# A change to a kernel

A Trainium2 kernel in raw Bass. Each change is traced through the code before it is run; then its result is given, and at the end why.

## The inputs

From the reference program:

~~~python
kernel_name = 'mk_flamingo_gated_d1_seqx_r4_4a05f3'
~~~

The reference program's inputs, by name, type and shape:

~~~text
x: float32 [16, 100, 256]
ctx_1024: float32 [16, 361, 256]
g_xattn: float32 [1]
g_ffn: float32 [1]
L0_xattn_Wq: float32 [256, 256]
L0_xattn_bq: float32 [256]
L0_xattn_Wk: float32 [256, 256]
L0_xattn_bk: float32 [256]
L0_xattn_Wv: float32 [256, 256]
L0_xattn_bv: float32 [256]
L0_xattn_Wh: float32 [256, 256]
L0_xattn_bh: float32 [256]
L0_ffn_norm_w: float32 [256]
L0_ffn_w1: float32 [1024, 256]
L0_ffn_w3: float32 [1024, 256]
L0_ffn_w2: float32 [256, 1024]
L0_ffn_gate_w: float32 [8, 256]
L0_ffn_a1: float32 [8, 16, 256]
L0_ffn_b1: float32 [8, 1024, 16]
L0_ffn_a3: float32 [8, 16, 256]
L0_ffn_b3: float32 [8, 1024, 16]
L0_ffn_a2: float32 [8, 16, 1024]
L0_ffn_b2: float32 [8, 256, 16]
~~~

## The kernel

This version passes the check below. Parts that the changes do not touch are left out, as marked.

~~~python
from contextlib import ExitStack
import concourse.bass as bass
from concourse import mybir
ALU = mybir.AluOpType
ACT = mybir.ActivationFunctionType
F32 = mybir.dt.float32
F32R = mybir.dt.float32r
U32 = mybir.dt.uint32
I32 = mybir.dt.int32
AX = mybir.AxisListType
B, S, D = 16, 100, 256
T, TP = 361, 362
H, DH = 16, 16
KT = D // 128
NQ = 4
T0 = [0, 121, 241]
TW = [121, 120, 120]
NT = len(T0)
UN = NQ * NT
VW = DH + 1
CS = 4 * S
# ... lines 22 to 28 left out
def program(nc, x, ctxT, g_x, g_f, wqT, bq, wkT, bk, wvT, bv, whT, bh,
            norm_w, w1T, w3T, w2T, agT, b1T, b3T, a2T, b2T, out):
    es = ExitStack()
    with es:
        sb = lambda n, s, d=F32: es.enter_context(nc.sbuf_tensor(n, s, d))
        sem = lambda n: es.enter_context(nc.semaphore(n))
        o_dram = nc.dram_tensor("o_dram", [B, H * S, DH], F32, kind="Internal").ap()
        v_dram = nc.dram_tensor("v_dram", [H * S, DH], F32, kind="Internal").ap()
        q_dram = nc.dram_tensor("q_dram", [2, 128, NC, 4 * KT * S], F32, kind="Internal").ap()
        xs = sb("xs", [S, B, D])
        ident = sb("ident", [128, 128])
# ... lines 40 to 78 left out
        sba = lambda n, s, d=F32: mid.enter_context(nc.sbuf_tensor(n, s, d))
        wst = sba("wst", [128, 2, KT, D])
        wkv = sba("wkv", [128, 2, 2, KT, D], F32R)
        craw = sba("craw", [128, 2, KT, TP])
        cth = sba("cth", [128, 2, 2, KT, TP], F32R)
        KS, QS = [None] * 3, [None] * 3
        KS[1] = sba("KS1", [97, 4, KT, TP], F32R)
        QS[1] = sba("QS1", [97, 4, 2, KT, S], F32R)
        kn = sba("kn", [128, 2, 2, KT, TP], F32R)
        for n in (2, 0):
            KS[n] = sba(f"KS{n}", [97, 4, KT, TP], F32R)
            QS[n] = sba(f"QS{n}", [97, 4, 2, KT, S], F32R)
        va = sba("va", [121, 3, NT, H, VW])
        pt = sba("pt", [121, UN, CS])
        wh = sba("wh", [128, KT, D])
        bqs = sba("bqs", [128, KT])
        bks = sba("bks", [128, KT])
# ... lines 96 to 102 stand in the diff
        xr = sba("xr", [S, D])
        ot = sba("ot", [128, KT, S])
        mid.close()
        w1h, w3h, b1h, b3h, a2h = [sb(n + "h", sh, F32R) for n, sh in shapes[0:5]]
        w2h = sb("w2h", [128, FT, D], F32R)
        agh = sb("agh", [128, KT, E_ + 2 * ER], F32R)
        tth, ttl, uth, utl, mk, wbT = [[None] * 2 for _ in range(6)]
        tth[0] = sb("tth0", [128, KT, CS], F32R)
        ttl[0] = sb("ttl0", [128, KT, CS], F32R)
# ... lines 112 to 127 left out
        with ExitStack() as half:
            zt = half.enter_context(nc.sbuf_tensor("zt", [ER, 2, CS], F32))
# ... lines 130 to 132 left out
        wbT[1] = sb("wbT1", [128, 2, CS])
        uth[1] = sb("uth1", [ER, 4, CS], F32R)
        utl[1] = sb("utl1", [ER, 4, CS], F32R)
        ps = [es.enter_context(nc.psum_tensor(f"bank{i}", [128, 512], F32)) for i in range(8)]
        pS, pT, pO, pP = ps[0:2], ps[2:5], ps[5], ps[6:8]
        pY, pU, pZ = ps[0:2], ps[2:4], ps[4:6]
        later = NC - 1
        bG = [ps[6]] + [ps[6]] * later
        bU = [(ps[1], ps[0])] + [(ps[7], ps[6])] * later
# ... lines 142 to 148 stand in the diff
        lo_f, hi_f = slice(0, FT // 2), slice(FT // 2, FT)
        pieces = [(ag[:], agh[:], agl[:])]
        for cs, fs in ((lo_half, lo_f), (hi_half, hi_f)):
# ... lines 152 to 158 stand in the diff
                 "pe_u a_uh d_ul pe_ix d_mk p_md pe_w a_wb d_u0 p_u1 pe_h1 pe_h3 a_sil d_hb d_aw a_awh p_awl d_aws a_sh p_sl "
                 "pe_z d_zt d_zm pe_fy pe_b2 a_fo d_fo pe_out f_out").split()
        m = {n: sem("s_" + n) for n in names}
        QD = 6 * 16
        kst = [[sem(f"s_kst{i}_{g}") for g in range(4)] for i in range(3)]
        klst = [[sem(f"s_klst{i}_{g}") for g in range(4)] for i in range(3)]
        q_first = sem("s_q_first")
        x_half = sem("s_x_half")
        ones_in = sem("s_ones_in")
# ... lines 168 to 172 left out
        ctx_sw = [sem(f"s_ctx_sw{i}") for i in range(2)]
# ... lines 174 to 176 left out
        def wait(eng, name, value):
            s = m[name] if isinstance(name, str) else name
            if isinstance(value, int) and value <= 0:
                return
            eng.wait_ge(s, value)
        STEPS = range(-2, B + 2)
        has_k = lambda i: 0 <= i + 2 < B
        has_s = lambda i: 0 <= i + 1 < B
        has_c = lambda i: 0 <= i + 3 < B
        has_u = lambda i: 0 <= i < B
        has_o = lambda i: 0 <= i - 1 < B
        has_y = lambda i: 0 <= i - 1 <= B
        @block.sync
        def _(sp):
# ... lines 191 to 193 left out
            sp.dma_start(wq[:], wqT).then_inc(m["wq_in"], 16)
            sp.dma_start(bqs[:], bq).then_inc(m["wq_in"], 16)
# ... lines 196 to 199 left out
            sp.wait_ge(m["ones"], 1)
# ... lines 201 to 207 left out
            def body(i):
                if i == -2:
# ... lines 210 to 214 left out
                    sp.wait_ge(m["zero"], 3)
                    sp.wait_ge(q_first, 32)
                    src = q_dram[0].rearrange("(g o p) c s -> o p g c s", g=4, o=2)
                    for row in (0, 64):
                        for odd in range(2):
                            sp.dma_start(QS[0][row + DH * odd:row + DH * odd + DH, :, odd, :, :].rearrange("p g j s -> p g (j s)").bitcast(F32),
# ... lines 221 to 226 left out
                if i == -1:
# ... lines 228 to 235 left out
                    sp.dma_start(v_dram.rearrange("(h s) d -> h s d", h=H), spread(bv.rearrange("(h o d) -> h o d", h=H, o=1), 1, S)).then_inc(m["w_in"], 16)
                    sp.dma_start(wh[:], whT).then_inc(m["w_in"], 16)
                if has_o(i):
                    wait(sp, "dve_on", i)
                    sp.dma_start(o_dram[i - 1].rearrange("(h s) d -> s h d", h=H), on[:]).then_inc(m["xo"], 16)
                if has_k(i) and i >= 0:
                    wait(sp, "pe_st", i * UN)
                    sp.wait_ge(m["pe_s"], i * H + H)
                    sp.wait_ge(m["act_kh"], KT * (i + 3))
                    k_stack(i + 2, 0)
                if has_k(i) and i >= 0:
                    for g in range(1, 4):
                        k_stack(i + 2, g)
                if i == 0:
                    sp.wait_ge(m["w_in"], 2 * 16)
                    sp.dma_start(xr[:], v_dram.rearrange("(r c) d -> r (c d)", c=H)).then_inc(m["xi"], 16)
                if has_o(i):
                    wait(sp, "xo", 16 * i)
                    wait(sp, "pe_onT", i)
                    sp.dma_start(xr[:], o_dram[i - 1].rearrange("(r c) d -> r (c d)", c=H)).then_inc(m["xi"], 16)
# ... lines 256 to 262 left out
        def _(pool):
            nc.gpsimd.memset(ident[:], 0.0).then_inc(m["ident_ok"], 1)
            pool.wait_ge(m["ident_ok"], 1)
            nc.gpsimd.affine_select(out=ident[:], in_=ident[:], compare_op=ALU.not_equal, fill=1.0, base=0,
                                    pattern=[[-1, 128]], channel_multiplier=1).then_inc(m["ident_ok"], 1)
            nc.gpsimd.iota(erow_i[:], pattern=[[0, 1]], base=0, channel_multiplier=1).then_inc(m["iota_ok"], 1)
            for n in range(3):
                nc.gpsimd.memset(QS[n][:].bitcast(F32), 0.0).then_inc(m["zero"], 1)
# ... lines 271 to 273 left out
            def ctx_low(b):
                if b == 1:
                    pool.wait_ge(m["ctx_ha"], 1)
                else:
                    pool.wait_ge(m["ctx_h"], b if b else 1)
                nc.gpsimd.tensor_tensor(cth[:, b % 2, 1], craw[:, b % 2], cth[:, b % 2, 0].bitcast(F32), ALU.subtract).then_inc(m["ctx_l"], 1)
            def q_load(b, row, hl):
                src = q_dram[hl].rearrange("(g o p) c s -> o p g c s", g=4, o=2)[:, :, :, b // 4, b % 4 * KT * S:(b % 4 + 1) * KT * S]
                for odd in range(2):
                    pool.dma_start(QS[b % 3][row + DH * odd:row + DH * odd + DH, :, odd, :, :].rearrange("p g j s -> p g (j s)").bitcast(F32),
                                   src[odd]).then_inc(qst[b % 3], 16)
            def ctx_load(b):
                wait(pool, "ctx_l", b - 1)
                pool.dma_start(craw[:, b % 2, :, 0:T], ctxT[b]).then_inc(ctx_sw[b % 2], 16)
# ... lines 288 to 303 left out
            pool.wait_ge(m["zero"], 3)
            pool.wait_ge(q_first, 32)
            src = q_dram[1].rearrange("(g o p) c s -> o p g c s", g=4, o=2)
            for odd in range(2):
                pool.dma_start(QS[0][32 + DH * odd:32 + DH * odd + DH, :, odd, :, :].rearrange("p g j s -> p g (j s)").bitcast(F32),
# ... lines 309 to 312 left out
            def body(i):
# ... lines 314 to 317 left out
                if i >= -1 and has_k(i):
                    wait(pool, "pe_st", i * UN)
# ... lines 320 to 323 left out
                if 2 <= i < B:
                    pool.wait_ge(m["xn_ok"], B - 2)
                    pool.wait_ge(m["tbh_ok"], 1)
                    for b in range(i - 2, B if i == B - 1 else i - 1):
                        nc.gpsimd.tensor_tensor(xs[:, b, :], xs[:, b, :], tbh[:], ALU.add).then_inc(m["xb_ok"], 1)
                if i >= 0 and has_k(i):
                    wait(pool, "pe_st", i * UN)
                    wait(pool, "pe_s", i * H + H)
                    k_stack_low(i + 2)
                if i >= -1 and has_c(i):
# ... lines 334 to 336 left out
                if i == -1:
                    pool.dma_start(bhs[:], spread(bh.rearrange("(o d) -> o d", o=1), 0, S)).then_inc(m["sm_in"], 16)
                    pool.dma_start(gx[:], spread(g_x.rearrange("(o d) -> o d", o=1), 0, 128)).then_inc(m["sm_in"], 16)
                    pool.dma_start(gf[:], spread(g_f.rearrange("(o d) -> o d", o=1), 0, 128)).then_inc(m["sm_in"], 16)
                    pool.dma_start(nw[:], norm_w).then_inc(m["sm_in"], 16)
# ... lines 342 to 393 left out
        def _(act):
            act.dma_start(xs[:, 2:4, :], x[2:4].rearrange("b s d -> s b d")).then_inc(x_half, 16)
            act.dma_start(wst[:, 0], wkT).then_inc(m["wk_in"], 16)
            act.dma_start(craw[:, 0, :, 0:T], ctxT[0]).then_inc(ctx_in[0], 16)
            act.dma_start(bks[:], bk).then_inc(m["wk_in"], 16)
            act.dma_start(wst[:, 1], wvT).then_inc(m["wv_in"], 16)
            act.dma_start(craw[:, 1, :, 0:T], ctxT[1]).then_inc(ctx_in[1], 16)
            def high_w(w):
                wait(act, ("wk_in", "wv_in")[w], (32, 16)[w])
                nc.scalar.activation(wkv[:, w, 0], wst[:, w], ACT.Copy).then_inc(m["wkv_h"], 1)
            def ctx_high():
# ... lines 405 to 410 stand in the diff
                                     (pT[2], pO)[n % 2][:, 0:2 * KT * S].rearrange("p (b k s) -> p b k s", b=2, k=KT),
                                     ACT.Copy).then_inc(m["xnT_ok"], 1)
            def q_high(c, j):
                act.wait_ge(m["q_mm"], c * KT + j + 1)
                wait(act, q_out[c % 2], 32 * (c // 2))
                if c == 2:
                    act.wait_ge(q_first, 32)
                nc.scalar.activation(qn[:, c % 2, 0, :, j, :], pT[j][:, 0:CS].rearrange("p (b s) -> p b s", b=4), ACT.Identity, bias=bqs[:, j:j + 1]).then_inc(m["q_h"], 1)
            def q_store(c):
# ... lines 420 to 422 left out
            def k_high(b, j):
                act.wait_ge(m["pe_k"], KT * b + j + 1)
                if j == 0 and b > 1:
                    for g in range(4):
                        wait(act, kst[(b - 2) % 3][g], stacked(32, b - 2, (b - 2) % 3))
                nc.scalar.activation(kn[:, b % 2, 0, j, :], pP[(1, 0)[j]][:, 0:TP], ACT.Identity,
                                     bias=bks[:, j:j + 1]).then_inc(m["act_kh"], 1)
            def v_out(b, t):
                bank = (pS[0], pS[1], pT[2])[t] if b == 0 else pP[1] if b == 1 and t == 1 else pP[0]
                act.wait_ge(m["pe_v"], NT * b + t + 1)
# ... lines 433 to 449 stand in the diff
                act.wait_ge(m["pe_st"], n + 1)
                wait(act, "pe_pv", n - UN + 1)
                nc.scalar.activation(pt[0:TW[t], u, :], pT[u % 3][0:TW[t], 0:CS], ACT.Exp,
                                     scale=float(DH) ** -0.5).then_inc(m["act_e"], 1)
            def normed(c):
                act.wait_ge(m["xnT_t"], 2 * c - 2)
                act.wait_ge(m["nmr_ok"], 3)
                act.wait_ge(m["xn_ok"], 6)
                for b in range(4 * c, 4 * c + 4):
                    nc.scalar.activation(xn[:, b % 8, :], xs[:, b, :], ACT.Identity, bias=nmr[:, b:b + 1],
                                         scale=rstd[:, b:b + 1]).then_inc(m["xn_ok"], 1)
            def rooted(n, b0, b1):
                act.wait_ge(m["st3"], n + 1)
                nc.scalar.activation(rstd[:, b0:b1], rv[:, b0:b1], ACT.Sqrt).then_inc(m["rstd_ok"], 1)
            rooted(0, 0, 4)
            act.wait_ge(m["nmr_ok"], 1)
            for b in range(2, 4):
                nc.scalar.activation(xn[:, b, :], xs[:, b, :], ACT.Identity, bias=nmr[:, b:b + 1], scale=rstd[:, b:b + 1]).then_inc(m["xn1_ok"], 1)
# ... lines 468 to 471 left out
            act.wait_ge(m["wq_in"], 32)
# ... lines 473 to 477 left out
            act.wait_ge(m["va_ok"], 1)
# ... lines 479 to 483 left out
            ctx_high()
            q_high(1, 0)
            q_high(1, 1)
            rooted(2, 8, B)
            k_high(1, 0)
            k_high(1, 1)
            normed(2)
            turned(4)
            turned(5)
# ... lines 493 to 498 stand in the diff
            turned(6)
            turned(7)
            nc.scalar.activation(warm_e[:], nmr[:, 0:1], ACT.Exp).then_inc(m["exp_ok"], 1)
            q_high(3, 0)
            q_high(3, 1)
            v_out(1, 2)
            def w_high(p):
                whole_w, high, low = pieces[p]
                if p == 0:
                    act.wait_ge(m["fw_in"], 11 * 16)
                    act.wait_ge(m["pe_v"], NT * B)
                    act.wait_ge(m["pe_st"], (B - 2) * UN)
                nc.scalar.activation(high, whole_w, ACT.Copy).then_inc(m["a_w"], 1)
# ... lines 512 to 516 left out
            def tokens_high(n, j):
                act.wait_ge(m["pe_t1"], 2 * n + j + 1)
                if n == 0:
                    act.wait_ge(m["pe_st"], (B - 2) * UN)
                bank = pX[n][j]
                nc.scalar.activation(tth[n % 2][:, j], bank[:, 0:CS], ACT.Copy, scale=nw[:, j:j + 1]).then_inc(m["a_tth"], 1)
# ... lines 523 to 525 left out
            def u_high(n, a):
                act.wait_ge(m["pe_u"], 2 * n + a + 1)
                nc.scalar.activation(uTh[:, a], bU[n][a][:, 0:CS], ACT.Copy).then_inc(m["a_uh"], 1)
            def weight_rows(n):
                act.wait_ge(m["pe_w"], n + 1)
                for slot in range(2):
                    nc.scalar.activation(wbT[n % 2][:, slot], bW[n][slot][:, 0:CS], ACT.Copy).then_inc(m["a_wb"], 1)
# ... lines 533 to 537 left out
            def slot_high(g, slot):
                act.wait_ge(m["d_aw"], 2 * g + slot + 1)
                wait(act, "pe_z", g - 1)
                nc.scalar.activation(awh[:, g % 2, slot], hb[:, slot], ACT.Copy).then_inc(m["a_awh"], 1)
            def sum_high(g):
                act.wait_ge(m["d_aws"], g + 1)
                wait(act, "pe_fy", g - 1)
                nc.scalar.activation(awsh[:, g % 2], aws[:], ACT.Copy).then_inc(m["a_sh"], 1)
            def out_half(c):
                act.wait_ge(m["pe_b2"], 2 * c + 1)
                nc.scalar.activation(fo[:, 0], pY[0][:, 0:CS], ACT.Copy).then_inc(m["a_fo"], 1)
            def body(i):
                b = i + 2
                if has_o(i):
# ... lines 552 to 558 stand in the diff
                expo(i, 1)
                if has_k(i):
                    k_high(b, 1)
                expo(i, 2)
                if i == B - 2:
                    w_high(0)
                expo(i, 3)
                expo(i, 4)
                expo(i, 5)
                if has_k(i):
                    wait(act, "pe_pv", i * UN)
                    v_out(b, 0)
# ... lines 571 to 591 stand in the diff
                    nc.scalar.activation(tgx[:], gx[:], ACT.Tanh).then_inc(m["tg_ok"], 1)
                    nc.scalar.activation(tgf[:], gf[:], ACT.Tanh).then_inc(m["tgf_ok"], 1)
                if i == 1:
                    q_store(3)
                if i == B - 3:
                    for k in range(4):
                        normed_x(0, k)
                if i == B - 2:
# ... lines 600 to 612 stand in the diff
                expo(i, 5)
                u_high(0, 0)
                u_high(0, 1)
                expo(i, 6)
                expo(i, 7)
                expo(i, 8)
                halves_of_weight(0)
                w_high(5)
                expo(i, 9)
# ... lines 622 to 627 left out
            act.wait_ge(m["pe_pv"], B * UN)
            act.wait_ge(m["pe_oT"], B - 1)
            nc.scalar.activation(osb[:].rearrange("p q s -> p (q s)"), pO[:, 0:CS], ACT.Copy).then_inc(m["act_o"], 1)
# ... lines 631 to 659 left out
        def _(dve):
            nc.vector.memset(va[:, :, :, :, DH:VW], 1.0).then_inc(m["va_ok"], 1)
            nc.vector.memset(craw[:, :, :, T:TP], 0.0).then_inc(m["craw_ok"], 1)
            nc.vector.memset(KS[0][96:97].bitcast(F32), 1.0).then_inc(m["ones"], 1)
            def ctx_high(b):
                if b == 0:
                    dve.wait_ge(ctx_in[0], 16)
                else:
                    dve.wait_ge(ctx_sw[b % 2], 16 * (b // 2))
                    dve.wait_ge(m["pe_v"], NT * (b - 1))
                nc.vector.tensor_copy(cth[:, b % 2, 0], craw[:, b % 2]).then_inc(m["ctx_h"], 1)
            def stat(c):
                dve.wait_ge(x_in[c], 16)
                for b in range(4 * c, 4 * c + 4):
                    if b == 2:
                        dve.wait_ge(x_half, 16)
                    nc.vector.bn_stats(stats[:, b, :], xs[:, b, :]).then_inc(m["st0"], 1)
            def spread_of(n, b0, b1):
                dve.wait_ge(m["st0"], b1)
                for b in range(b0, b1):
                    nc.vector.bn_aggr(mv[:, b, :], stats[:, b, :]).then_inc(m["st1"], 1)
                dve.wait_ge(m["st1"], b1)
                nc.vector.tensor_scalar(rv[:, b0:b1], mv[:, b0:b1, 1], LN_EPS, None, ALU.add).then_inc(m["st2"], 1)
                dve.wait_ge(m["st2"], n + 1)
                nc.vector.reciprocal(rv[:, b0:b1], rv[:, b0:b1]).then_inc(m["st3"], 1)
            def shift_of(n, b0, b1):
                dve.wait_ge(m["rstd_ok"], n + 1)
                nc.vector.scalar_tensor_tensor(nmr[:, b0:b1], mv[:, b0:b1, 0], -1.0, rstd[:, b0:b1], ALU.mult, ALU.mult).then_inc(m["nmr_ok"], 1)
                dve.wait_ge(m["nmr_ok"], n + 1)
            def normed(b0, b1):
                for b in range(b0, b1):
                    nc.vector.tensor_scalar(xn[:, b % 8, :], xs[:, b, :], rstd[:, b:b + 1], nmr[:, b:b + 1],
                                            ALU.mult, ALU.add).then_inc(m["xn_ok"], 1)
# ... lines 693 to 697 left out
            def k_low(b, j):
# ... lines 699 to 702 left out
                nc.vector.scalar_tensor_tensor(kn[:, b % 2, 1, j, :], pP[(1, 0)[j]][:, 0:TP], bks[:, j:j + 1],
# ... lines 704 to 750 left out
            def weights_of_two(n):
                dve.wait_ge(m["a_th"], n + 1)
                for slot, half in ((0, 0.5), (1, -0.5)):
                    nc.vector.tensor_scalar(pk[:, 2 + slot], th[:], half, 0.5, ALU.mult, ALU.add).then_inc(m["d_wk"], 1)
# ... lines 755 to 796 left out
            def added(c, pair):
                dve.wait_ge(m["pe_out"], 2 * c + pair + 1)
                xb = xs[:, 4 * c + 2 * pair:4 * c + 2 * pair + 2, :].rearrange("p b d -> p (b d)")
                nc.vector.scalar_tensor_tensor(xb, ps[6 + pair][0:S, 0:2 * D], tgf[0:S, :], xb, ALU.mult, ALU.add).then_inc(m["f_out"], 1)
            def shares(i):
                dve.wait_ge(m["pe_oT"], i)
                o3 = pP[1][0:S, :].rearrange("p (h c) -> p h c", c=32)
                nc.vector.reciprocal(rz[:].rearrange("p (h o) -> p h o", o=1), o3[:, :, DH:VW]).then_inc(m["dve_rz"], 1)
            def quotient(i):
                o3 = pP[1][0:S, :].rearrange("p (h c) -> p h c", c=32)
                dve.wait_ge(m["dve_rz"], i)
                wait(dve, "xo", 16 * (i - 1))
                nc.vector.tensor_tensor(on[:], o3[:, :, 0:DH], spread(rz[:].rearrange("p (h o) -> p h o", o=1), 2, DH),
                                        ALU.mult).then_inc(m["dve_on"], 1)
            def turned_o(i):
                dve.wait_ge(m["pe_onT"], i)
                nc.vector.tensor_copy(ot[:].rearrange("p k s -> p (k s)"), pP[1][:, 0:KT * S]).then_inc(m["dve_ot"], 1)
            def first_sum(i):
                dve.wait_ge(m["pe_y"], i)
                wait(dve, "xb_ok", i - 1)
                nc.vector.scalar_tensor_tensor(xs[:, i - 2, :], pP[1][0:S, 0:D], tgx[0:S, :], xs[:, i - 2, :],
                                               ALU.mult, ALU.add).then_inc(m["dve_x1"], 1)
# ... lines 819 to 826 stand in the diff
            nc.vector.tensor_scalar(erow_s[:], erow_i[:], 4, None, ALU.logical_shift_right).then_inc(m["erow_s"], 1)
            dve.wait_ge(m["erow_s"], 1)
            nc.vector.tensor_copy(erow[:], erow_s[:]).then_inc(m["erow_ok"], 1)
            dve.wait_ge(m["erow_ok"], 1)
            stat(0)
            spread_of(0, 0, 4)
            shift_of(0, 0, 4)
            normed(0, 2)
            ctx_high(0)
            stat(1)
            dve.wait_ge(m["wq_in"], 32)
# ... lines 838 to 851 left out
            head(0, 0)
            head(0, 1)
            spread_of(2, 8, B)
            head(0, 2)
            head(0, 3)
            shift_of(2, 8, B)
            k_low(1, 0)
            head(0, 4)
            head(0, 5)
            k_low(1, 1)
            head(0, 6)
            head(0, 7)
            q_low(2, 0)
            head(0, 8)
            q_low(2, 1)
            head(0, 9)
            ctx_high(2)
            head(0, 10)
            head(0, 11)
            head(0, 12)
            q_low(3, 0)
            head(0, 13)
            q_low(3, 1)
            head(0, 14)
            head(0, 15)
            def body(i):
                b = i + 2
                head(i + 1, 0)
# ... lines 880 to 894 stand in the diff
                head(i + 1, 8)
                if i == B - 2:
                    tokens_low(0, 0)
                head(i + 1, 9)
                head(i + 1, 10)
                head(i + 1, 11)
                if has_y(i):
                    turned_o(i)
                head(i + 1, 12)
# ... lines 904 to 911 stand in the diff
                    dve.wait_ge(m["pe_y"], 1)
                    dve.wait_ge(m["tg_ok"], 1)
                    nc.vector.tensor_tensor(bhs[:], pP[1][0:S, 0:D], bhs[:], ALU.add).then_inc(m["bh_ok"], 1)
                    dve.wait_ge(m["bh_ok"], 1)
                    nc.vector.tensor_scalar(tbh[:], bhs[:], tgx[0:S, :], None, ALU.mult).then_inc(m["tbh_ok"], 1)
                elif has_y(i):
                    first_sum(i)
                if 0 <= i - 3 < 11:
# ... lines 920 to 998 left out
        def _(pe):
            mm = nc.tensor.matmul
            pe.wait_ge(m["ident_ok"], 2)
            def turn(n):
                if n == 1:
                    pe.wait_ge(m["xn1_ok"], 2)
                else:
                    pe.wait_ge(m["xn_ok"], 2 * n + 2 if n == 0 else 2 * n)
                if n == 2:
                    pe.wait_ge(m["act_v"], 3)
                wait(pe, "xnT_ok", n - 1)
                for k in range(2):
                    for j in range(KT):
                        last = nc.tensor.transpose((pT[2], pO)[n % 2][:, (k * KT + j) * S:(k * KT + j + 1) * S],
                                                   xn[:, (2 * n + k) % 8, j * 128:(j + 1) * 128], ident[0:S, 0:S])
                last.then_inc(m["xnT_t"], 1)
            def q_proj(c, j):
                if j == 0:
                    pe.wait_ge(m["wq_in"], 32)
                    pe.wait_ge(m["xnT_ok"], 2 * c + 2)
# ... lines 1019 to 1029 left out
            def k_part(b, j, p0, p1):
                for p in range(p0, p1):
                    (hw, hc), k = TERMS[p // KT], p % KT
                    last = mm(pP[(1, 0)[j]][:, 0:TP], wkv[:, 0, hw, k, j * 128:(j + 1) * 128],
                              cth[:, b % 2, hc, k, :], start=p == 0, stop=p == 5)
                if p1 == 6:
                    last.then_inc(m["pe_k"], 1)
            def v_proj(b, t):
                v_part(b, t, 0, 6)
            def v_part(b, t, p0, p1):
                bank = (pS[0], pS[1], pT[2])[t] if b == 0 else pP[1] if b == 1 and t == 1 else pP[0]
                for p in range(p0, p1):
                    (hw, hc), k = TERMS[p // KT], p % KT
                    last = mm(bank[0:TW[t], 0:D], cth[:, b % 2, hc, k, T0[t]:T0[t] + TW[t]],
                              wkv[:, 1, hw, k, :], start=p == 0, stop=p == 5)
                if p1 == 6:
                    last.then_inc(m["pe_v"], 1)
            def s_head(b, h):
                n = b * H + h
                g, j = h // 4, h % 4 // 2
                if h == 0:
                    if b == 0:
                        pe.wait_ge(qs0, 64)
                    wait(pe, qst[b % 3], stacked(QD, b, b % 3) - (64 if b % 3 == 0 else 0))
                if h % 4 == 0:
                    wait(pe, kst[b % 3][g], stacked(32, b, b % 3))
                    wait(pe, klst[b % 3][g], stacked(16, b, b % 3))
                if b == 0 and h < 2:
                    pe.wait_ge(m["act_v"], h + 1)
# ... lines 1059 to 1075 stand in the diff
                              KS[b % 3][:, q, j, T0[t]:T0[t] + TW[t]],
                              QS[b % 3][:, q, :, j, :], start=True, stop=True)
                last.then_inc(m["pe_st"], 1)
            def pv_unit(b, u):
                n = b * UN + u
# ... lines 1081 to 1086 stand in the diff
                    last = mm(pO[32 * g:32 * g + VW, q * S:(q + 1) * S], va[0:TW[t], b % 3, t, 4 * q + g, :],
                              pt[0:TW[t], u, g * S:(g + 1) * S], start=t == 0, stop=t == NT - 1)
                last.then_inc(m["pe_pv"], 1)
            def o_turn(i):
# ... lines 1091 to 1097 stand in the diff
                    last = nc.tensor.transpose(pP[1][0:S, q * 128:(q + 1) * 128], osb[:, q, :], ident[:])
# ... lines 1099 to 1105 stand in the diff
                    wait(pe, "dve_x1", i - 2)
                wait(pe, "xi", 16 * i)
                for j in range(KT):
                    last = nc.tensor.transpose(pP[1][:, j * S:(j + 1) * S],
                                               xr[:, j * 128:(j + 1) * 128], ident[0:S, 0:S])
                last.then_inc(m["pe_onT"], 1)
            def y_proj(i):
                wait(pe, "dve_ot", i)
                if i == 1:
                    pe.wait_ge(m["w_in"], 2 * 16)
                for k in range(KT):
                    last = mm(pP[1][0:S, 0:D], ot[:, k, :], wh[:, k, :], start=k == 0, stop=k == KT - 1)
                last.then_inc(m["pe_y"], 1)
            tt, ut, agw = (tth, ttl), (uth, utl), (agh, agl)
            def token_turn(n, j):
# ... lines 1121 to 1127 stand in the diff
                    pe.wait_ge(m["dve_x1"], B)
                else:
                    pe.wait_ge(m["f_out"], 2 * (n - 1))
                pe.wait_ge(m["a_tx"], 4 * n + 4)
                for k in range(4):
                    last = nc.tensor.transpose(bank[:, k * S:(k + 1) * S], tx[:, k, j * 128:(j + 1) * 128], ident[0:S, 0:S])
                last.then_inc(m["pe_t1"], 1)
            def gate(n):
                if n == 0:
                    pe.wait_ge(m["p_w"], 1)
                    pe.wait_ge(m["dve_s"], H * B)
                pe.wait_ge(m["d_ttl"], 2 * n + 2)
                for k in range(4):
                    for t, (hw, hc) in enumerate(TERMS):
                        for j in range(KT):
                            last = mm(bG[n][0:S, k * E_:(k + 1) * E_], tt[hc][n % 2][:, j, k * S:(k + 1) * S],
                                      agw[hw][:, j, 0:E_], start=t + j == 0, stop=t + j == 3)
                last.then_inc(m["pe_g"], 1)
            def u_proj(n):
                for a in range(2):
# ... lines 1148 to 1154 stand in the diff
                                      tt[hc][n % 2][:, j, :], start=t + j == 0, stop=t + j == 3)
                    last.then_inc(m["pe_u"], 1)
            def index_turn(n):
                pe.wait_ge(m["d_ul"], 2 * n + 2)
                pe.wait_ge(m["d_ix"], n + 1)
                for slot in range(2):
                    for k in range(4):
                        last = nc.tensor.transpose(bI[n][slot][:, k * S:(k + 1) * S], spread(pk[:, slot, k:k + 1], 1, 128), ident[0:S, 0:S])
                last.then_inc(m["pe_ix"], 1)
            def weight_turn(n):
                pe.wait_ge(m["d_mk"], 2 * n + 2)
                pe.wait_ge(m["d_wk"], 2 * n + 2)
                for slot in range(2):
                    for k in range(4):
                        last = nc.tensor.transpose(bW[n][slot][:, k * S:(k + 1) * S], spread(pk[:, 2 + slot, k:k + 1], 1, 128), ident[0:S, 0:S])
                last.then_inc(m["pe_w"], 1)
            def up(g, a):
                c, f = g // FT, g % FT
                fs = slice(f * 128, (f + 1) * 128)
                if g == 0:
                    pe.wait_ge(m["act_e"], B * UN)
# ... lines 1176 to 1202 left out
            def low(g):
                c, f = g // FT, g % FT
                if g == 0:
                    pe.wait_ge(m["act_o"], B)
# ... lines 1207 to 1219 left out
            def down(g, half):
                c, f = g // FT, g % FT
                ds = slice(half * 128, (half + 1) * 128)
                if f == 0 and c:
                    pe.wait_ge(m[("a_fo", "d_fo")[half]], c)
                if half == 0:
# ... lines 1226 to 1232 left out
                for t, (hw, hc) in enumerate(TERMS):
                    last = mm(pY[half][:, 0:CS], (w2h, w2l)[hw][:, f, ds], (awsh, awsl)[hc][:, g % 2], start=f + t == 0, stop=False)
                if half:
                    last.then_inc(m["pe_fy"], 1)
            def down_low(c):
                pe.wait_ge(m["d_zm"], c + 1)
                for half in range(2):
                    mm(pY[half][:, 0:CS], b2s[:, half * 128:(half + 1) * 128], zm[:], start=False, stop=True).then_inc(m["pe_b2"], 1)
            def out_turn(c):
# ... lines 1242 to 1244 left out
                for k in range(4):
                    for half in range(2):
                        col = k % 2 * D + half * 128
                        last = nc.tensor.transpose(ps[6 + k // 2][0:S, col:col + 128], fo[:, half, k * S:(k + 1) * S], ident[:])
                    if k % 2:
                        last.then_inc(m["pe_out"], 1)
            for _ in range(34):
                nc.tensor.transpose(pP[0][:, 0:128], ident[:], ident[:])
# ... lines 1253 to 1266 left out
            s_head(0, 0)
            s_head(0, 1)
            pe.wait_ge(m["dve_kl"], 1)
            k_proj(1, 0)
            s_head(0, 2)
            s_head(0, 3)
            pe.wait_ge(m["dve_kl"], 2)
            k_proj(1, 1)
            s_head(0, 4)
            s_head(0, 5)
            s_head(0, 6)
            turn(4)
            turn(5)
            s_head(0, 7)
            q_proj(2, 0)
            s_head(0, 8)
            pe.wait_ge(m["dve_kl"], 3)
# ... lines 1284 to 1294 stand in the diff
            turn(7)
            q_proj(3, 0)
            s_head(0, 13)
            q_proj(3, 1)
            s_head(0, 14)
            pe.wait_ge(m["act_v"], 4)
            v_proj(1, 2)
            s_head(0, 15)
            pe.wait_ge(ones_in, 32)
            pe.wait_ge(m["xnT_ok"], 2 * NC)
            pe.wait_ge(m["q_l"], KT * NC + KT)
            def body(i):
# ... lines 1307 to 1394 stand in the diff
                pv_unit(i, 0)
                pv_unit(i, 1)
                pv_unit(i, 2)
                o_turn(i)
                u_proj(0)
                st_unit(i, 6)
                st_unit(i, 7)
                st_unit(i, 8)
                pv_unit(i, 3)
# ... lines 1404 to 1406 left out
                st_unit(i, 9)
                st_unit(i, 10)
                st_unit(i, 11)
# ... lines 1410 to 1412 left out
                on_turn(i)
# ... lines 1414 to 1421 left out
            for g in range(NC * FT):
# ... lines 1423 to 1442 left out
                if g < 2:
                    on_turn(B + g)
# ... lines 1445 to 1497 left out
~~~

## The check

Each version is built for the chip and then run in the instruction-level simulator with its race detector on. The run must end, and the outputs must be finite and agree with the reference within bounds. A version can fail by a data race, a semaphore race, a deadlock, NaN or inf, wrong values, a read of memory that it has not written, or a refusal by the build. The simulator fills memory that was never written with NaN and refuses most reads of bytes that still belong to an earlier tile. The race detector takes semaphore waits and drains, with what follows from them, as order. Queue order serves between TensorE's matmuls and transposes, except in the row-tile case below; on another engine it does not order a compute instruction's write after an earlier compute instruction's read, whatever the distance. It also counts as data races, when nothing orders them, two engines on one PSUM bank and 32-partition quadrant, reads included; two matmuls from different row tiles of one tiling mode into one bank and quadrant; and two Pool instructions in which different Q7 cores both read or both write the same 16 partitions, the cores being counted from each operand's start partition. A wait on an engine's compute instruction covers its earlier compute instructions. Most reads of SBUF or PSUM bytes last written under another tensor's name are refused, padding included.

## Change 1, to the kernel above

~~~diff
--- before.py
+++ after.py
@@ -96,7 +96,6 @@
         bhs = sba("bhs", [S, D])
         tbh = sba("tbh", [S, D])
         nmax = sba("nmax", [S, H])
-        crow = sba("crow", [H // 2, 2, S], F32R)
         osb = sba("osb", [128, NQ, S])
         rz = sba("rz", [S, H])
         on = sba("on", [S, H, DH])
@@ -142,7 +141,7 @@
         bI = [(ps[6], ps[1])] + [(ps[6], ps[7])] * later
         bW = [(ps[0], ps[6])] + [(ps[6], ps[7])] * later
         pX = [(ps[6], ps[6])] + [ps[6:8]] * later
-        row_bank = lambda b, half: ps[0] if (b, half) == (B - 1, 1) else pP[(1, 0)[half]]
+        row_bank = lambda b, g: ps[0] if (b, g) == (B - 1, 2) else (pP[1] if b == 0 else pO, pP[1], pP[0], pO)[g]
         TERMS = ((0, 0), (1, 0), (0, 1))
         up_w, up_b = ((w1h, w1l), (w3h, w3l)), ((b1h, b1l), (b3h, b3l))
         lo_half, hi_half = slice(0, F // 2), slice(F // 2, F)
@@ -152,7 +151,7 @@
             pieces += [(w1[:, :, cs], w1h[:, :, cs], w1l[:, :, cs]), (w3[:, :, cs], w3h[:, :, cs], w3l[:, :, cs]),
                        (b1s[:, cs], b1h[:, cs], b1l[:, cs]), (b3s[:, cs], b3h[:, cs], b3l[:, cs]),
                        (a2[:, fs], a2h[:, fs], a2l[:, fs]), (w2[:, fs], w2h[:, fs], w2l[:, fs])]
-        names = ("wq_in wk_in wv_in w_in sm_in cr_a cr_b exp_ok xo xi zero craw_ok ident_ok st0 st1 st2 st3 rstd_ok nmr_ok xb_ok xn_ok xn1_ok xnT_t xnT_ok ones va_ok "
+        names = ("wq_in wk_in wv_in w_in sm_in exp_ok xo xi zero craw_ok ident_ok st0 st1 st2 st3 rstd_ok nmr_ok xb_ok xn_ok xn1_ok xnT_t xnT_ok ones va_ok "
                  "q_mm q_h q_l tg_ok bh_ok tbh_ok wkv_h wkv_l ctx_ha ctx_h ctx_l pe_k act_kh dve_kl pe_v act_v "
                  "pe_cT act_c pe_s dve_s pe_st act_e pe_pv act_o pe_oT dve_rz dve_on pe_onT dve_ot pe_y dve_x1 done "
                  "fw_in iota_ok erow_s erow_ok tgf_ok g0 g1 nw a_w p_w a_tx pe_t1 a_tth d_ttl pe_g d_lg d_max d_idx d_dm d_ix a_th d_wk "
@@ -405,6 +404,10 @@
                 act.wait_ge(ctx_in[1], 16)
                 act.wait_ge(m["craw_ok"], 1)
                 nc.scalar.activation(cth[:, 1, 0], craw[:, 1], ACT.Copy).then_inc(m["ctx_ha"], 1)
+            def ctx_high_of(b):
+                act.wait_ge(ctx_sw[b % 2], 16 * (b // 2))
+                act.wait_ge(m["pe_v"], NT * (b - 1))
+                nc.scalar.activation(cth[:, b % 2, 0], craw[:, b % 2], ACT.Copy).then_inc(m["ctx_h"], 1)
             def turned(n):
                 act.wait_ge(m["xnT_t"], n + 1)
                 nc.scalar.activation(xnT[:, :, 2 * n * S:2 * (n + 1) * S].rearrange("p k (b s) -> p b k s", b=2),
@@ -433,17 +436,10 @@
                 nc.scalar.activation(va[0:TW[t], b % 3, t, :, 0:DH],
                                      bank[0:TW[t], 0:D].rearrange("p (h d) -> p h d", h=H),
                                      ACT.Copy).then_inc(m["act_v"], 1)
-            def row_out(b, half):
-                row_copy(b, half)
-                row_send(b, half)
-            def row_copy(b, half):
-                act.wait_ge(m["pe_cT"], 2 * b + half + 1)
-                wait(act, ("cr_a", "cr_b")[half], 16 * b)
-                nc.scalar.activation(crow[:, half, :], row_bank(b, half)[0:H // 2, 0:S], ACT.Copy).then_inc(m["act_c"], 1)
-            def row_send(b, half):
-                act.wait_ge(m["act_c"], 2 * b + half + 1)
-                act.dma_start(QS[b % 3][96:97, 2 * half:2 * half + 2, :, :, :].rearrange("o a b c d -> o (a b c d)").bitcast(F32),
-                              crow[:, half, :].bitcast(F32)).then_inc(m[("cr_a", "cr_b")[half]], 16)
+            def row_out(b, g):
+                act.wait_ge(m["pe_cT"], 4 * b + g + 1)
+                nc.scalar.activation(QS[b % 3][96:97, g, :, :, :].rearrange("o b c d -> o (b c d)"), row_bank(b, g)[0:1, 0:CS],
+                                     ACT.Copy).then_inc(m["act_c"], 1)
             def expo(b, u):
                 n = b * UN + u
                 t = u % NT
@@ -493,6 +489,7 @@
             q_high(2, 0)
             row_out(0, 0)
             q_high(2, 1)
+            row_out(0, 1)
             v_out(1, 0)
             normed(3)
             v_out(1, 1)
@@ -552,7 +549,8 @@
                     wait(act, "pe_pv", i * UN)
                     wait(act, "pe_oT", i - 1)
                     nc.scalar.activation(osb[:].rearrange("p q s -> p (q s)"), pO[:, 0:CS], ACT.Copy).then_inc(m["act_o"], 1)
-                row_out(i, 1)
+                row_out(i, 2)
+                row_out(i, 3)
                 expo(i, 0)
                 if has_k(i):
                     k_high(b, 0)
@@ -571,21 +569,23 @@
                 if i == B - 2:
                     tokens_high(0, 0)
                 expo(i, 6)
-                row_copy(i + 1, 0)
+                row_out(i + 1, 0)
                 expo(i, 7)
+                row_out(i + 1, 1)
                 if has_k(i):
                     v_out(b, 1)
                 if i == B - 2:
                     w_high(1)
                 expo(i, 8)
                 expo(i, 9)
-                row_send(i + 1, 0)
                 if i == B - 2:
                     tokens_high(0, 1)
                 expo(i, 10)
                 expo(i, 11)
                 if has_k(i):
                     v_out(b, 2)
+                if has_c(i):
+                    ctx_high_of(i + 3)
                 if i == 0:
                     q_store(2)
                     act.wait_ge(m["sm_in"], 4 * 16)
@@ -600,13 +600,14 @@
                     w_high(2)
                     w_high(3)
             def last_step(i):
-                row_out(i, 1)
+                row_out(i, 2)
                 expo(i, 0)
                 expo(i, 1)
                 expo(i, 2)
                 act.wait_ge(m["pe_pv"], i * UN)
                 act.wait_ge(m["pe_oT"], i - 1)
                 nc.scalar.activation(osb[:].rearrange("p q s -> p (q s)"), pO[:, 0:CS], ACT.Copy).then_inc(m["act_o"], 1)
+                row_out(i, 3)
                 w_high(4)
                 expo(i, 3)
                 expo(i, 4)
@@ -819,8 +820,8 @@
             def head(b, h):
                 n = b * H + h
                 dve.wait_ge(m["pe_s"], n + 1)
-                if h % 8 == 0:
-                    wait(dve, "pe_cT", 2 * b - 1 + h // 8)
+                if h % 4 == 0:
+                    wait(dve, "pe_cT", 4 * b - 3 + h // 4)
                 pos = h // 4 * 4 + h % 2 * 2 + h % 4 // 2
                 nc.vector.tensor_reduce(nmax[:, pos:pos + 1], pS[h % 2][0:S, 0:T], AX.X, ALU.max, negate=True).then_inc(m["dve_s"], 1)
             dve.wait_ge(m["iota_ok"], 1)
@@ -880,15 +881,15 @@
                 head(i + 1, 1)
                 head(i + 1, 2)
                 head(i + 1, 3)
+                head(i + 1, 4)
                 if has_k(i):
                     k_low(b, 0)
-                head(i + 1, 4)
                 head(i + 1, 5)
                 if has_k(i):
                     k_low(b, 1)
+                head(i + 1, 6)
                 if has_o(i):
                     shares(i)
-                head(i + 1, 6)
                 head(i + 1, 7)
                 if has_o(i):
                     quotient(i)
@@ -904,8 +905,6 @@
                 if i == B - 2:
                     tokens_low(0, 1)
                 head(i + 1, 13)
-                if has_c(i):
-                    ctx_high(i + 3)
                 head(i + 1, 14)
                 head(i + 1, 15)
                 if i == 1:
@@ -1059,17 +1058,20 @@
                 wait(pe, "dve_s", n - 1)
                 mm(pS[h % 2][0:S, 0:TP], QS[b % 3][0:96, g, h % 2, j, :], KS[b % 3][0:96, g, j, :],
                    start=True, stop=True).then_inc(m["pe_s"], 1)
-            def row_turn(b, half):
-                wait(pe, "dve_s", H * b + 8 * half + 8)
-                nc.tensor.transpose(row_bank(b, half)[0:H // 2, 0:S], nmax[:, 8 * half:8 * half + 8],
-                                    ident[0:S, 0:S]).then_inc(m["pe_cT"], 1)
+            def row_turn(b, g):
+                pe.wait_ge(m["dve_s"], H * B if (b, g) == (B - 1, 2) else H * b + 4 * g + 4)
+                if row_bank(b, g) is pO:
+                    wait(pe, "act_o", b if g == 3 else b - 1)
+                    if b and g == 0:
+                        pe.wait_ge(m["act_c"], 4 * b)
+                for k in range(4):
+                    last = nc.tensor.transpose(row_bank(b, g)[0:1, k * S:(k + 1) * S], nmax[:, 4 * g + k:4 * g + k + 1], ident[0:S, 0:S])
+                last.then_inc(m["pe_cT"], 1)
             def st_unit(b, u):
                 n = b * UN + u
                 q, t = u // NT, u % NT
-                if u == 0:
-                    wait(pe, "cr_a", 16 * (b + 1))
-                if u == UN // 2:
-                    wait(pe, "cr_b", 16 * (b + 1))
+                if t == 0:
+                    pe.wait_ge(m["act_c"], 4 * b + q + 1)
                 wait(pe, "act_e", n - 2)
                 for j in range(KT):
                     last = mm(pT[u % 3][0:TW[t], j * 2 * S:(j + 1) * 2 * S],
@@ -1081,6 +1083,7 @@
                 q, t = u // NT, u % NT
                 if u == 0:
                     wait(pe, "act_o", b)
+                    pe.wait_ge(m["act_c"], min(4 * b + 5, 4 * B))
                     pe.wait_ge(m["act_v"], NT * (b + 1))
                 pe.wait_ge(m["act_e"], n + 1)
                 for g in range(4):
@@ -1091,7 +1094,7 @@
                 if has_k(i):
                     wait(pe, "dve_kl", KT * (i + 2) + 1)
                 else:
-                    wait(pe, "act_c", min(2 * i + 1, 2 * B))
+                    wait(pe, "act_c", min(4 * i + 2, 4 * B))
                     wait(pe, "dve_x1", i - 2)
                 wait(pe, "act_o", i)
                 for q in range(NQ):
@@ -1099,7 +1102,7 @@
                 last.then_inc(m["pe_oT"], 1)
             def on_turn(i):
                 if has_s(i):
-                    wait(pe, "act_c", 2 * i + 3)
+                    pe.wait_ge(m["act_c"], 4 * i + 6)
                 elif has_o(i):
                     wait(pe, "dve_on", i)
                 else:
@@ -1121,7 +1124,7 @@
                 bank = pX[n][j]
                 if n == 0:
                     if j == 0:
-                        pe.wait_ge(m["act_c"], 2 * (B - 1))
+                        pe.wait_ge(m["act_c"], 4 * (B - 1))
                     else:
                         pe.wait_ge(m["d_ttl"], 1)
                 elif n == 1:
@@ -1148,7 +1151,7 @@
                     if a and n:
                         pe.wait_ge(m["d_lg"], n + 1)
                     elif a:
-                        pe.wait_ge(m["act_c"], 2 * B)
+                        pe.wait_ge(m["act_c"], 4 * B)
                     for t, (hw, hc) in enumerate(TERMS):
                         for j in range(KT):
                             last = mm(bU[n][a][:, 0:CS], agw[hw][:, j, E_ + a * ER:E_ + (a + 1) * ER],
@@ -1284,11 +1287,13 @@
             row_turn(0, 0)
             q_proj(2, 1)
             s_head(0, 9)
+            pe.wait_ge(m["act_c"], 1)
+            row_turn(0, 1)
             pe.wait_ge(m["dve_kl"], 4)
             v_proj(1, 0)
             s_head(0, 10)
             s_head(0, 11)
-            pe.wait_ge(m["act_c"], 1)
+            pe.wait_ge(m["act_c"], 2)
             v_proj(1, 1)
             s_head(0, 12)
             turn(6)
@@ -1307,88 +1312,93 @@
                 b = i + 2
                 s_head(i + 1, 0)
                 wait(pe, "act_v", min(NT * (i + 2), NT * B))
-                wait(pe, "act_c", 2 * i)
-                row_turn(i, 1)
-                st_unit(i, 0)
+                wait(pe, "act_c", 4 * i)
+                row_turn(i, 2)
                 s_head(i + 1, 1)
                 if has_k(i):
                     if i == 2:
                         pe.wait_ge(m["tbh_ok"], 1)
-                    pe.wait_ge(m["act_c"], 2 * i + 1)
+                    pe.wait_ge(m["act_c"], 4 * i + 2)
                     wait(pe, "dve_x1", i - 2)
                     pe.wait_ge(m["ctx_h"], b)
                     k_part(b, 0, 0, 3)
+                row_turn(i, 3)
                 s_head(i + 1, 2)
                 if has_k(i):
                     pe.wait_ge(m["ctx_l"], b + 1)
                     k_part(b, 0, 3, 6)
                 s_head(i + 1, 3)
-                if has_k(i):
-                    pe.wait_ge(m["act_c"], 2 * i + 2)
+                st_unit(i, 0)
+                st_unit(i, 1)
+                s_head(i + 1, 4)
+                if has_k(i):
+                    pe.wait_ge(m["act_c"], 4 * i + 3)
                     k_part(b, 1, 0, 3)
-                s_head(i + 1, 4)
-                st_unit(i, 1)
                 if has_k(i):
                     k_part(b, 1, 3, 6)
                 s_head(i + 1, 5)
                 st_unit(i, 2)
+                st_unit(i, 3)
+                s_head(i + 1, 6)
                 if has_o(i):
                     o_turn(i)
-                st_unit(i, 3)
                 st_unit(i, 4)
-                s_head(i + 1, 6)
+                s_head(i + 1, 7)
                 if i == B - 2:
                     token_turn(0, 0)
-                s_head(i + 1, 7)
                 st_unit(i, 5)
                 if has_k(i):
                     pe.wait_ge(m["dve_kl"], KT * b + 2)
                     v_part(b, 0, 0, 3)
+                st_unit(i, 6)
+                if has_k(i):
                     v_part(b, 0, 3, 6)
-                st_unit(i, 6)
                 s_head(i + 1, 8)
                 st_unit(i, 7)
+                row_turn(i + 1, 0)
                 s_head(i + 1, 9)
                 st_unit(i, 8)
                 if has_o(i):
                     pe.wait_ge(m["dve_on"], i)
                 else:
                     pe.wait_ge(m["dve_kl"], KT * b + 1)
-                row_turn(i + 1, 0)
+                row_turn(i + 1, 1)
                 if has_k(i):
                     pe.wait_ge(m["act_v"], NT * b + 1)
                     v_part(b, 1, 0, 3)
                 s_head(i + 1, 10)
                 if has_k(i):
                     v_part(b, 1, 3, 6)
-                if has_y(i):
-                    on_turn(i)
                 s_head(i + 1, 11)
                 if i == B - 2:
                     token_turn(0, 1)
                 st_unit(i, 9)
+                if has_y(i):
+                    on_turn(i)
                 st_unit(i, 10)
                 s_head(i + 1, 12)
+                st_unit(i, 11)
                 if has_k(i):
                     pe.wait_ge(m["act_v"], NT * b + 2)
                     v_part(b, 2, 0, 3)
-                    v_part(b, 2, 3, 6)
                 s_head(i + 1, 13)
-                st_unit(i, 11)
                 if has_y(i):
                     y_proj(i)
                 s_head(i + 1, 14)
+                if has_k(i):
+                    v_part(b, 2, 3, 6)
                 s_head(i + 1, 15)
                 for u in range(UN):
                     pv_unit(i, u)
             def last_step(i):
                 pe.wait_ge(m["act_v"], NT * B)
-                pe.wait_ge(m["act_c"], 2 * i)
-                row_turn(i, 1)
+                pe.wait_ge(m["act_c"], 4 * i)
+                row_turn(i, 2)
                 st_unit(i, 0)
                 st_unit(i, 1)
                 st_unit(i, 2)
                 gate(0)
+                row_turn(i, 3)
                 st_unit(i, 3)
                 st_unit(i, 4)
                 st_unit(i, 5)
~~~

### Trace

1. Hunks in order.
 - `crow` (800 bytes per partition) goes; the later `osb`, `rz`, `on`, `xr` and `ot` move down.
 - `row_bank(b, g)`: g=0 pO (pP[1] when b=0), g=1 pP[1], g=2 pP[0] (ps[0] when b=15), g=3 pO. Here pO is bank 5, pP[0] bank 6, pP[1] bank 7.
 - Semaphores `cr_a`, `cr_b` go.
 - ACT gains `ctx_high_of`; `row_out` writes QS row 96 directly, with `act_c` counting 4 per batch. ACT prologue, body and `last_step` are reordered.
 - DVE `head` waits per four heads; its body loses `ctx_high(i + 3)` and moves `shares` and `k_low`.
 - PE `row_turn`, `st_unit`, `pv_unit`, `o_turn`, `on_turn`, `token_turn` and `u_proj` get new `act_c` numbers; the prologue, body and `last_step` are reordered.

2. Layout of the new row. `row_turn` puts `nmax[:, 4g+k]` at columns k*100..k*100+99 of partition 0. `pos = h//4*4 + h%2*2 + h%4//2` gives k = 2*(h%2)+j. The destination `QS[96:97, g, :, :, :]` is ordered (h%2, j, s), so the k order agrees. `st_unit` reads `QS[:, q, :, j, :]` with KS row 96 equal to 1. Four columns of 100 fill exactly the CS=400 columns that ACT reads, 1600 of a bank's 2048 bytes.

3. Legality. ScalarE may read PSUM and write SBUF; the start partitions are 0 and 96. The output is F32R, as `crow` was, so the rounding before the matmul remains. The transpose takes [100,1] to [1,100] with a 100x100 identity, fp32 throughout.

4. Can row 96 be written too early? The zero fill by Pool is waited before the q loads (`zero`, 3), those before `s_head`, and `pe_cT` follows the heads. Batch b-3's `st_unit` reads precede `row_turn(b)` on PE, so the ACT wait on `pe_cT` covers them. The q DMAs and `s_head` use rows 0-95 only. `st_unit` at q waits 4b+q+1, which is exactly `row_out(b,q)`.

5. nmax reuse. `head(b, h)` at h=0,4,8,12 waits `pe_cT` 4b-3, 4b-2, 4b-1, 4b. The count after `row_turn(b-1,g)` is 4(b-1)+g+1, the same numbers. For b=0 all are at most 0 and skipped. No later turn is demanded by an earlier head.

6. pO, middle trip i=5. `row_turn(5,3)` waits `act_o` 5, the copy of batch 4, which ACT makes at the top of body 5. `row_turn(6,0)` waits `act_o` 5 and `act_c` 24, so `row_out(5,3)` has read the bank. `pv_unit(5,0)` waits `act_c` 25, meaning `row_out(6,0)` has read it. All pv units come after, so no open accumulation loses its bits to a transpose. First trip: PE waited `xnT_ok` 2*NC, so ACT's `turned` reads of pO are over before `row_turn(0,3)`.

7. pP[1]. Prologue: `row_turn(0,0)`, then `act_c` 1, then `row_turn(0,1)`, then `act_c` 2 before `v_proj(1,1)`. ACT issues `row_out(0,0)`, `q_high(2,1)`, `row_out(0,1)`, and `q_proj(2,1)` is already issued, so nothing blocks. Body: `k_part(b,0)` waits `act_c` 4i+2 and `dve_x1` i-2. `row_turn(i+1,1)` follows `dve_on` i, after `quotient` has read the o transpose; at i=0 it follows `dve_kl` KT*b+1. `on_turn` waits 4i+6, which is `row_out(i+1,1)`.

8. pP[0]. `row_turn(i,2)` follows `act_v` NT*(i+2), so v of batch i+1 is out. `k_part(b,1)` waits 4i+3, the read by `row_out(i,2)`. The split `v_part(b,2)` spans `y_proj` and two heads, but those use bank 7 and the pS banks. `v_part(b,0)` split round `st_unit(i,6)` is likewise in a different bank.

9. Does the moved PE order close a cycle? PE issues row 2, the first half of k part 0, row 3, the second half of k part 0, st 0, st 1, k part 1. ACT goes osb, row 2, row 3, exp 0, `k_high` 0, exp 1, `k_high` 1. DVE does head 4, `k_low` 0, head 5, `k_low` 1, head 6, `shares`. `s_head(6)` needs head 4 only; `o_turn` needs `k_low` 0, whose PE input is earlier. `row_turn(i+1,0)` needs head 3. `turned_o` after head 11 needs `on_turn`, which is issued after `s_head(11)` and st 9; it needs exp 7 and its xr load, neither later on PE. `s_head(12)` needs head 10, before `turned_o`. No cycle appears.

10. `ctx_high_of`. `ctx_h` has two incrementing engines: DVE for b=0 and 2 (counts 1, 2), ACT for b=3 onward. Could ACT increment before DVE's second? ACT comes after `v_out(2,2)`, which waits for `pe_v` of batch 2; that v follows `k_part(2)` behind `ctx_h` 2. DVE's increment is therefore ordered first. `ctx_high_of(3)` waits `ctx_sw[1]` 16 and `pe_v` 6, releasing cth[1] from batch 1. PE in body 1 waits `ctx_h` 3, which is met. The craw pad columns are ordered by ACT's earlier `craw_ok` wait. Last trip i=12 makes batch 15. The next `ctx_load` waits `ctx_l`, whose Pool subtraction waited `ctx_h`, so craw is free.

11. Waits dropped from DVE with that call: `ctx_sw` and `pe_v` NT*(i+2). The printed DVE work in the body takes its own waits (`pe_s`, `pe_onT`, `pe_y`). The waits of `k_low` lie in omitted lines.

12. Last step, i=15. `row_turn(15,2)` goes to ps[0] and waits `dve_s` 256, so head 14's read of pS[0] is complete. `row_turn(15,3)` waits `act_o` 15, made by ACT after exp 2; st 0-2 are already issued and `gate(0)` does not need that copy. `st_unit(15,3)` needs `act_c` 62 and st 9 needs 64. `u_proj` a=1 on ps[0] waits 64. `token_turn(0,0)` on bank 6 waits 60, past `row_out(14,2)`. `o_turn(15)` waits 62, the bank 7 row.

13. The overlay. Dropping `crow` lowers `osb` to `ot` by 800 bytes, while tensors opened after `mid.close()` keep their offsets. Could a late tensor now meet live `osb`, `xr` or `ot` bytes? F and the tensors of the omitted allocation lines decide which names lie there, so the printed lines neither close nor confirm it.

14. Weighing. The bank hand-offs, counts and layouts agree on first, middle and last trips. The riskiest new access is the transposes in pO between accumulations; `pe.wait_ge(m["act_c"], min(4 * b + 5, 4 * B))` together with the `act_o` waits closes it. The remaining doubt is the shifted overlay of step 13, which would be a data race if real. The forecast is a pass.

Verdict before the run: it passes the check (chance of passing: 75 in 100).

### Result

The version passed the check. It also gave the right result on a Trainium2 chip.

## Why change 1 passed

A near version failed with a data race:

~~~text
PsumBankConflict: PSUM bank conflict (core 0): PE WRITE(bank0) and the earlier DVE READ(bank0) both use PSUM bank 0, partitions 0-31, and nothing orders them: the earlier instruction is DVE instruction #444 and engine PE is only synchronized with DVE instructions through #443.
Prior Instruction I-3674 : DVE TensorReduce wait:S[s_pe_s]>=255 out=[dt.float32@nmax_set+13:[[16, 100], [1, 1]]] in=[dt.float32@bank0_set:[[512, 100], [1, 361]]] op=AluOpType.max axis=AxisListType.X negate=True  update:S[s_dve_s]++1
[cut]
~~~

From that version to this one:

~~~diff
--- before.py
+++ after.py
@@ -602,5 +602,4 @@
             def last_step(i):
                 row_out(i, 2)
-                row_out(i, 3)
                 expo(i, 0)
                 expo(i, 1)
@@ -609,4 +608,5 @@
                 act.wait_ge(m["pe_oT"], i - 1)
                 nc.scalar.activation(osb[:].rearrange("p q s -> p (q s)"), pO[:, 0:CS], ACT.Copy).then_inc(m["act_o"], 1)
+                row_out(i, 3)
                 w_high(4)
                 expo(i, 3)
@@ -1060,5 +1060,5 @@
                    start=True, stop=True).then_inc(m["pe_s"], 1)
             def row_turn(b, g):
-                wait(pe, "dve_s", H * b + 4 * g + 4)
+                pe.wait_ge(m["dve_s"], H * B if (b, g) == (B - 1, 2) else H * b + 4 * g + 4)
                 if row_bank(b, g) is pO:
                     wait(pe, "act_o", b if g == 3 else b - 1)
@@ -1395,9 +1395,9 @@
                 pe.wait_ge(m["act_c"], 4 * i)
                 row_turn(i, 2)
-                row_turn(i, 3)
                 st_unit(i, 0)
                 st_unit(i, 1)
                 st_unit(i, 2)
                 gate(0)
+                row_turn(i, 3)
                 st_unit(i, 3)
                 st_unit(i, 4)
~~~

The tightest place is the last batch's third row. `row_bank` sends (B - 1, 2) to `ps[0]`, bank 0, which is also `pS[0]`, where the even heads' scores lie. For b = 15, g = 2 the row values need only `dve_s` 16*15 + 4*2 + 4 = 252, but bank 0 is free only after head 14 has been read.

In the near version PE's best knowledge came from `wait(pe, "dve_s", n - 1)` in `s_head(15, 15)`, n = 255: 254, through head 13. The message shows this: the unordered TensorReduce waits `s_pe_s` >= 255, so n = 254, head 14, writing column 13 of `nmax`. This version waits `H * B` = 256, which covers it. The kernel before the change had 256 there too, since its (B - 1, 1) turn waited 16*15 + 8 + 8.

The rule is the check's, and the Trainium skill's PSUM page says two engines in one bank and quadrant at once raise a hardware error.

The other hunks prevent a deadlock, not run: `row_turn(15, 3)` waits `act_o` 15, while ACT's `row_out(15, 3)` stood before the copy that raises it and waited `pe_cT` 64.

The trace in hindsight. The forecast was right. Step 12 decided it: `row_turn(15,2)` on `ps[0]` waits 256, so head 14's read is over, and `row_turn(15,3)` gets `act_o` 15 after exp 2. The last step named pO as the riskiest access; the near run broke at bank 0, which step 12 had already closed. Step 13 left the shifted overlay open because the allocation lines are left out; the passed check settles it for the simulator. Step 11 rested on the left-out waits of `k_low`; the pass shows no race there in that run.

To carry over. When a PSUM transpose is moved to finer pieces in a bank borrowed from another use, check its wait twice: once for the values it reads, and once for the last reader of the bank it overwrites, which may need the higher count.
